# A change to a kernel

A Trainium2 kernel in raw Bass. Each change is traced through the code before it is run; then its result is given, and at the end why.

## The inputs

The reference program's inputs, by name, type and shape:

~~~text
L0_attn_x: float32 [4, 1024, 256]
L0_attn_miu_x: float32 [1, 1, 256]
L0_attn_lam: float32 [5, 1, 1, 256]
L0_attn_A: float32 [256, 160]
L0_attn_Bp: float32 [5, 32, 256]
L0_attn_td_miu: float32 [1, 1, 256]
L0_attn_tdA: float32 [256, 64]
L0_attn_tdB: float32 [64, 256]
L0_attn_u: float32 [4, 64]
L0_attn_Wk: float32 [256, 256]
L0_attn_Wv: float32 [256, 256]
L0_attn_Wr: float32 [256, 256]
L0_attn_Wo: float32 [256, 256]
L0_attn_Wg1: float32 [256, 160]
L0_attn_Wg2: float32 [160, 256]
L0_attn_gamma: float32 [256]
L0_attn_beta: float32 [256]
L0_ffn_Wr: float32 [256, 8]
L0_ffn_br: float32 [8]
L0_ffn_W1: float32 [8, 256, 512]
L0_ffn_b1: float32 [8, 512]
L0_ffn_W2: float32 [8, 512, 256]
L0_ffn_b2: float32 [8, 256]
~~~

## The kernel

This version passes the check below. Parts that the changes do not touch are left out, as marked.

~~~python
from contextlib import ExitStack
import numpy as np
import concourse.bass as bass
from concourse import mybir
F32 = mybir.dt.float32
F32R = mybir.dt.float32r
I32 = mybir.dt.int32
U32 = mybir.dt.uint32
ALU = mybir.AluOpType
ACT = mybir.ActivationFunctionType
AX = mybir.AxisListType
P = 128
NB, T, C = 4, 1024, 256
TOK = NB * T
CC = C // P
HEAD = 64
H2 = P // HEAD
NT = TOK // P
NCH = T // P
HID, E = 512, 8
HC = HID // P
# ... lines 22 to 28 left out
LEVELS = [0, 1, 2, 4, 8, 16]
UB = NB // 2
UN = UB * P
# ... lines 32 to 38 stand in the diff
NCONST = 3 * P
# ... lines 40 to 46 stand in the diff
NLEV = len(LEVELS)
NPAIR = NLEV + 2
LSTEP = 512 // (CC * UB)
NGROW = 7
NJ = 2 * NB
# ... lines 52 to 55 left out
def nth(u, c, n):
    return 2 * n + u + 1 if c == 0 else 5 * seq(u, c) + n + 1
def program(nc, io):
    with ExitStack() as ctx:
        def sb(name, shape, dt=F32):
            return ctx.enter_context(nc.sbuf_tensor(name, shape, dt))
        xnT = sb("xnT", [P, CC, NB, T + 1])
        w1 = sb("w1", [P, E * CC * HID])
        w2 = sb("w2", [P, E * HC * C])
        b1c = sb("b1c", [P, E * HC])
# ... lines 66 to 72 left out
        gab = sb("gab", [P, 2, C])
        con = sb("con", [P, NCONST])
        msk = sb("msk", [P, len(LEVELS), LEAF], U32)
# ... lines 76 to 81 stand in the diff
        cd = sb("cd", [P, 2, NS, UN])
        mix = sb("mix", [P, 3, CC, UB, P])
        ba = sb("ba", [P, CC, UB, P])
        R = sb("R", [P, 2, CC, UB, P])
# ... lines 86 to 96 left out
        Kt, zT = yn, sq
        res = sb("res", [P, 2, UB, C])
        xs = sb("xs", [P, 2, C])
# ... lines 100 to 106 stand in the diff
        PS = [ctx.enter_context(nc.psum_tensor(f"PS{n}", [P, 512], F32)) for n in range(4)]
        YB = ctx.enter_context(nc.psum_tensor("YB", [P, 1024], F32))
        G = PS[0:2]
        FA, FB = PS[2], PS[3]
        LL = ctx.enter_context(nc.psum_tensor("LL", [P, 1024], F32))
# ... lines 112 to 131 stand in the diff
        def flat(a):
            return a.rearrange("p b n -> p (b n)")
        def flat4(a):
# ... lines 135 to 137 left out
        def bcast(a, n):
            return a.rearrange("p (g o) -> p g o", o=1).broadcast_to([a.shape[0], a.shape[1], n])
# ... lines 140 to 142 left out
        rout = aT1[:, 0:NROUTE]
        xall = w1[:, 0:NT * C].rearrange("p (n c) -> p n c", n=NT)
        xxb = [D[:, u, :].rearrange("p (c n) -> p c n", c=CC) for u in range(2)]
        xtok = w2[:, 0:NT * C].rearrange("p (n c) -> p n c", n=NT)
        codes_f = [t[:, :, :, :, :].rearrange("p u c b n -> p (u c b n)")[:, 0:TC5] for t in (R, K)]
        cdf = cd[:, :, :, :].rearrange("p u s n -> p (u s n)")
        codes_h = [cdf[:, 2 * u * TC5:(2 * u + 1) * TC5] for u in range(2)]
        codes_l = [cdf[:, (2 * u + 1) * TC5:(2 * u + 2) * TC5] for u in range(2)]
        lgs = hs[:, 0:NT * E]
# ... lines 152 to 158 stand in the diff
        xres = io["x"].rearrange("(u b k p) c -> k u p b c", u=2, b=UB, k=NCH)
# ... lines 160 to 165 stand in the diff
            return xnT[:, :, j // 2, 512 * (j % 2) + shift:512 * (j % 2) + shift + 512]
        def moments_of(j):
            h = j % 2
# ... lines 169 to 171 left out
        def pair_of(j):
            return G if j % 2 == 0 else [FA, FB]
        def kept(d, j, t):
            return d[:, TC5 * (4 * j + t):TC5 * (4 * j + t + 1)]
        def xunit(u, c, shift):
            return xnT[:, :, UB * u:UB * (u + 1), c * P + shift:c * P + shift + P]
        def mixture(u, c, n):
            if (u, c) == (1, 0):
                return (yn, z, sq)[n % 3][:, :, :].rearrange("p b n -> p (b n)").rearrange("p (c b n) -> p c b n", c=CC, b=UB)
            return mix[:, n % 3, :, :, :]
        def mixed_in(u, c, n, cc):
            return mixture(u, c, n)[:, cc, :, :].rearrange("p b n -> p (b n)")
        def steps(u, c):
            if (u, c) == (1, 0):
                return xs[:, :, :].rearrange("p t c -> p (t c)").rearrange("p (c b n) -> p c b n", c=CC, b=UB)
# ... lines 187 to 191 left out
        def bank(u, c, name):
            return [FA, FB][USE[name] % 2] if (u, c) == (1, 0) else G[(USE[name] + u) % 2]
        def setup_done(eng):
            eng.wait_ge(s["sc"], NJ)
            eng.wait_ge(s["hm"], NJ)
            eng.wait_ge(s["h"], NJ)
            eng.wait_ge(s["hi"], NJ)
            eng.wait_ge(s["lo"], NJ)
            eng.wait_ge(s["ls"], 1)
        def tensor_program(pe):
            def ln_transpose(j):
                pe.wait_ge(s["xna"], j + 1)
                pe.wait_ge(s["xnd"], j + 1)
                if j == 0:
                    pe.wait_ge(s["c1"], 80)
                elif j > 1:
                    pe.wait_ge(s["sc"], j - 1)
                for cc in range(CC):
                    for t in range(4):
                        i1 = pe.transpose(pair_of(j)[cc][:, P * t:P * (t + 1)], xtok[:, 4 * j + t, cc * P:(cc + 1) * P], ident)
                i1.then_inc(s["tr"])
            def ln_logits(j):
# ... lines 214 to 218 left out
                i1.then_inc(s["lg"])
            def ln_codes(j):
                pe.wait_ge(s["xx"], j + 1)
# ... lines 222 to 228 left out
                i1.then_inc(s["hm"])
            def counts():
                oh = flat(res[:, 0, :, :])[:, 256:512]
# ... lines 232 to 237 stand in the diff
                    pe.wait_ge(s[f"cr{u}"], CRN * (c + 1))
                    if q > 1:
                        pe.wait_ge(s["r"], q)
                    elif q:
                        pe.wait_ge(s["step"], 9)
# ... lines 243 to 245 left out
                elif n == 2:
                    pe.wait_ge(s["m"], nth(u, c, 1))
                elif n == 3:
                    pe.wait_ge(s["d"], q + 1)
                else:
                    pe.wait_ge(s["m"], nth(u, c, 3))
# ... lines 252 to 255 left out
            def decay_down(u, c):
                q = seq(u, c)
                pe.wait_ge(s["x"], nth(u, c, 0))
                pe.wait_ge(s["m"], nth(u, c, 0))
# ... lines 260 to 275 left out
            def key(u, c):
                q = seq(u, c)
                pe.wait_ge(s["x"], nth(u, c, 1))
                pe.wait_ge(s["m"], nth(u, c, 2))
                project(u, c, "k", wk, 1).then_inc(s["km"])
            def value(u, c):
                q = seq(u, c)
                pe.wait_ge(s["x"], nth(u, c, 2))
# ... lines 284 to 289 left out
            def receptance(u, c):
                q = seq(u, c)
                pe.wait_ge(s["x"], nth(u, c, 3))
                pe.wait_ge(s["v"], q + 1)
                project(u, c, "r", wr, 3).then_inc(s["rm"])
            def gate_down(u, c):
                q = seq(u, c)
                pe.wait_ge(s["x"], nth(u, c, 4))
                pe.wait_ge(s["m"], nth(u, c, 4))
# ... lines 299 to 353 left out
            def read_out(u, c, b):
                q = seq(u, c)
                if b == 0:
                    pe.wait_ge(s["spread"], q + 1)
                    pe.wait_ge(s["v"], q + 1)
                    if q > 1:
# ... lines 360 to 365 stand in the diff
                    for h in range(H2):
                        i1 = pe.matmul(Y[:, at + HEAD * h:at + HEAD * (h + 1)], AT[:, u, h, cc, b, :],
                                       V[:, u, b, cc * P + h * HEAD:cc * P + (h + 1) * HEAD], start=False, stop=(h == H2 - 1))
# ... lines 369 to 388 left out
            def gated_back(u, c):
                pe.wait_ge(s["z"], seq(u, c) + 1)
                for b in range(UB):
                    for cc in range(CC):
                        i1 = pe.transpose(Y[:, b * C + cc * P:b * C + (cc + 1) * P], z[:, b, cc * P:(cc + 1) * P], ident)
# ... lines 394 to 399 left out
                i1.then_inc(s["om"])
            number = {}
# ... lines 402 to 407 stand in the diff
                    pe.wait_ge(s["fh"], f)
                for cc in range(CC):
                    i1 = pe.transpose(FA[:, cc * P:(cc + 1) * P], xs[:, f % 2, cc * P:(cc + 1) * P], ident)
                i1.then_inc(s["fxt"])
                number[f] = pe.value_load(expert[0:1, f:f + 1], min_val=0, max_val=E - 1)
            def hidden(f):
                pe.wait_ge(s["fx"], f + 1)
                if f:
                    pe.wait_ge(s["fy"], f)
                else:
                    pe.wait_ge(s["ew1"], 144)
                for cc in range(CC):
                    i1 = pe.matmul(FB[:, :], xsT[:, cc, :], w1[:, bass.ds(number[f] * (CC * HID) + cc * HID, HID)], start=(cc == 0), stop=(cc == 1))
                i1.then_inc(s["fhm"])
            def hidden_back(f):
                pe.wait_ge(s["fhc"], f + 1)
                for k in range(HC):
                    i1 = pe.transpose(FA[:, k * P:(k + 1) * P], hs[:, k * P:(k + 1) * P], ident)
                i1.then_inc(s["fht"])
            def down(f):
                pe.wait_ge(s["fh"], f + 1)
                if f == 0:
                    pe.wait_ge(s["ew2"], 128)
                for k in range(HC):
                    i1 = pe.matmul(FB[:, 0:C], hsT[:, k, :], w2[:, bass.ds(number[f] * (HC * C) + k * C, C)], start=(k == 0), stop=(k == HC - 1))
                i1.then_inc(s["fym"])
            for j in range(NJ + 1):
                if j < NJ:
# ... lines 436 to 446 left out
            mixed(1, 0, 1)
            decay_down(0, 0)
# ... lines 449 to 462 stand in the diff
            level(0, 0, 0)
            value(1, 0)
# ... lines 465 to 475 left out
            for c in range(NCH - 1):
                f = FPT * c
                key_back(0, c)
                mixed(0, c + 1, 0)
                tokens(f)
# ... lines 481 to 495 left out
                tokens(f + 1)
# ... lines 497 to 588 left out
        def vector_program(dve):
            def moments(j):
                st, mv, rs, nm = moments_of(j)
# ... lines 592 to 594 left out
                i1.then_inc(s["bn"])
                dve.wait_ge(s["bn"], j + 1)
                if j > 1:
                    dve.wait_ge(s["xna"], j - 1)
                for t in range(4):
                    i1 = dve.bn_aggr(mv[:, t, :], st[:, t, :])
                i1.then_inc(s["ag"])
                dve.wait_ge(s["ag"], j + 1)
                dve.tensor_scalar(rs, mv[:, :, 1], EPS_LN, None, ALU.add).then_inc(s["ve"])
            def normalise(j):
                st, mv, rs, nm = moments_of(j)
                dve.wait_ge(s["rs"], j + 1)
                dve.scalar_tensor_tensor(nm, mv[:, :, 0], -1.0, rs, ALU.mult, ALU.mult).then_inc(s["nm"])
                for t in (2, 3):
                    i1 = dve.tensor_scalar(xtok[:, 4 * j + t, :], xall[:, 4 * j + t, :], mv[:, t, 0:1], rs[:, t:t + 1], ALU.subtract, ALU.mult)
                i1.then_inc(s["xnd"])
            def shifted(j):
                dve.wait_ge(s["tc"], j + 1)
                dve.wait_ge(s["sc"], j + 1)
                for cc in range(CC):
                    i1 = dve.scalar_tensor_tensor(xxb[j % 2][:, cc, :], xrow(j, 0)[:, cc, :], cvec(MX, cc), xxb[j % 2][:, cc, :], ALU.mult, ALU.add)
                i1.then_inc(s["xx"])
            def low_codes(j):
                dve.wait_ge(s["hi"], j + 1)
                if j > 1:
                    dve.wait_ge(s[f"cl{j % 2}"], CSN * (j // 2))
                dve.tensor_tensor(codes_l[j % 2].bitcast(F32R), codes_f[j % 2], codes_h[j % 2], ALU.subtract).then_inc(s["lo"])
            def logits():
                dve.wait_ge(s["lg"], NJ)
                dve.tensor_tensor(Lg, L[0][:, 0:NT * E].rearrange("p (t e) -> p t e", e=E),
                                  brr[:, :].rearrange("p (o e) -> p o e", o=1).broadcast_to([P, NT, E]), ALU.add).then_inc(s["ls"])
            def weights():
                dve.wait_ge(s["c2"], 80)
                dve.tensor_copy(bst[:, :, :], braw).then_inc(s["step"])
                dve.wait_ge(s["step"], 1)
                at = slice(2 * LORA, 4 * LORA)
                dve.tensor_tensor(bst[at, :, :], braw[at, :, :], bst[at, :, :].bitcast(F32), ALU.subtract).then_inc(s["bst"])
            def centred():
# ... lines 633 to 635 left out
                dve.tensor_reduce(mwv, wv3, AX.X, ALU.add).then_inc(s["step"])
                dve.wait_ge(s["step"], 2)
                dve.tensor_scalar(mwv, mwv, 1.0 / HEAD, None, ALU.mult).then_inc(s["step"])
                dve.wait_ge(s["step"], 3)
                dve.tensor_tensor(wv3, wv3, bcast(mwv, HEAD), ALU.subtract).then_inc(s["wvc"])
            def area(n):
                return flat(res[:, n // 2, :, :])[:, 256 * (n % 2):256 * (n % 2) + 256].rearrange("p (t e) -> p t e", e=E)
            ex, oh, pre, tot = (area(n) for n in range(4))
# ... lines 644 to 647 left out
            def step(n, i1):
                i1.then_inc(s["step"])
                dve.wait_ge(s["step"], n)
            def probabilities():
                dve.wait_ge(s["ls"], 1)
                step(4, dve.tensor_reduce(m1, Lg, AX.X, ALU.max))
                dve.tensor_tensor(ex, Lg, bcast(m1, E), ALU.subtract).then_inc(s["step"])
                dve.wait_ge(s["exp"], 1)
                step(6, dve.tensor_reduce(m1, ex, AX.X, ALU.add))
                dve.reciprocal(m1, m1).then_inc(s["step"])
                dve.wait_ge(s["step"], 7)
                dve.tensor_tensor(ex, ex, bcast(m1, E), ALU.mult).then_inc(s["ve"])
                dve.wait_ge(s["ve"], NJ + 1)
                dve.tensor_reduce(prob[:, :], ex, AX.X, ALU.max).then_inc(s["ve"])
                dve.wait_ge(s["ve"], NJ + 2)
                dve.tensor_tensor(oh, ex, bcast(prob[:, :], E), ALU.is_equal).then_inc(s["ve"])
                dve.wait_ge(s["ve"], NJ + 3)
                dve.wait_ge(s["c2"], 80)
                dve.tensor_tensor(oh, oh, rank8, ALU.mult).then_inc(s["ve"])
                dve.wait_ge(s["ve"], NJ + 4)
                dve.tensor_reduce(m1, oh, AX.X, ALU.max).then_inc(s["ve"])
                dve.wait_ge(s["ve"], NJ + 5)
                dve.tensor_tensor(oh, rank8, bcast(m1, E), ALU.is_equal).then_inc(s["step"])
            def totals_of_tiles():
                dve.wait_ge(s["cnt"], 1)
                dve.tensor_copy(pre, FA[:, 0:NT * E].rearrange("p (t e) -> p t e", e=E))
                step(9, dve.tensor_copy(tot, FB[:, 0:NT * E].rearrange("p (t e) -> p t e", e=E)))
                for e in range(E):
                    i1 = dve.tensor_tensor_scan(ex[:, :, e], tot[:, :, e], tot[:, :, e], 0.0, ALU.add, ALU.bypass)
                step(10, i1)
            def tiles_of_experts():
                cnt = ex[:, NT - 1, :]
                cmp = lgs.rearrange("p (e j) -> p e j", e=E)
                tile_at = rout[:, TILE_AT:TILE_AT + E * NT].rearrange("p (e j) -> p e j", e=E)
                step(11, dve.tensor_tensor(cmp, bcast(cnt, NT), tile_at, ALU.is_gt))
                step(12, dve.tensor_reduce(tl, cmp, AX.X, ALU.add))
                step(13, dve.tensor_tensor_scan(en, tl, tl, 0.0, ALU.add, ALU.bypass))
                step(14, dve.tensor_tensor(tl, en, tl, ALU.subtract))
                step(15, dve.tensor_scalar(tl, tl, float(P), None, ALU.mult))
            def places():
                step(16, dve.tensor_tensor(pre, pre, ex, ALU.add))
                step(17, dve.tensor_tensor(pre, pre, tot, ALU.subtract))
                step(18, dve.tensor_tensor(pre, pre, tl.rearrange("p (o e) -> p o e", o=1).broadcast_to([P, NT, E]), ALU.add))
            def slots():
# ... lines 692 to 697 stand in the diff
                ef = small[0:1, 0:FT]
                dve.wait_ge(s["slot"], 1)
                step(21, dve.tensor_tensor(w2c, tno, en[0:1, 0:E - 1].rearrange("p (o e) -> p o e", o=1).broadcast_to([1, FT, E - 1]), ALU.is_ge))
                step(22, dve.tensor_reduce(ef, w2c, AX.X, ALU.add))
                dve.tensor_copy(expert[:, :], ef).then_inc(s["ex"])
            def difference(u, c):
                q = seq(u, c)
                dve.tensor_tensor(steps(u, c), xunit(u, c, 0), xunit(u, c, 1), ALU.subtract).then_inc(s["ba"])
            def mixed(u, c, n):
                q = seq(u, c)
                dve.wait_ge(s["mm"], nth(u, c, n))
# ... lines 709 to 723 left out
                for cc in range(CC):
                    i1 = dve.scalar_tensor_tensor(
                        mixed_in(u, c, n, cc), bk[:, cc * UN:(cc + 1) * UN], cvec(LAM + CC * n, cc),
                        steps(u, c)[:, cc, :, :].rearrange("p b n -> p (b n)"), ALU.add, ALU.mult)
                i1.then_inc(s["m"])
            def added(u, c, n):
                dve.wait_ge(s["m"], nth(u, c, n))
                buf = mixture(u, c, n)
                dve.tensor_tensor(buf, buf, xunit(u, c, 1), ALU.add).then_inc(s["x"])
            def key(u, c):
# ... lines 734 to 738 left out
                dve.scalar_tensor_tensor(flat4(K[:, u]), D[:, u, 0:COLS], 1.0, bank(u, c, "k")[:, :], ALU.min, ALU.mult).then_inc(s["k"])
# ... lines 740 to 756 left out
            def grow(u, c, B, i):
# ... lines 758 to 772 left out
                dve.tensor_tensor(totals(u, 2 * B), tt[:, :, 0], tt[:, :, 1], ALU.mult).then_inc(s["gr"])
# ... lines 774 to 778 left out
            def decay_state(u, c):
# ... lines 780 to 783 left out
                for h in range(H2):
                    rows = slice(HEAD * h, HEAD * (h + 1))
                    Sh = S[rows, u, :, HEAD * h:HEAD * (h + 1)].rearrange("p (b c) i -> p c b i", b=UB)
                    for cc in range(CC):
                        i1 = dve.tensor_tensor(Sh[:, cc], Sh[:, cc], bcast(tot_[rows, cc * UB:(cc + 1) * UB], HEAD), ALU.mult)
                i1.then_inc(s["S_dec"])
            def add_state(u, c):
# ... lines 791 to 793 left out
                for h in range(H2):
                    rows = slice(HEAD * h, HEAD * (h + 1))
                    Sh = S[rows, u, :, HEAD * h:HEAD * (h + 1)]
                    i1 = dve.tensor_tensor(Sh, Sh, heads(BB[rows, 0:UB * CC * HEAD]), ALU.add)
                i1.then_inc(s["S_new"])
            def variance(u, c):
                q = seq(u, c)
                dve.wait_ge(s["sq"], q + 1)
                dve.tensor_reduce(gv, heads(flat(sq)), AX.X, ALU.add).then_inc(s["va"])
                dve.wait_ge(s["va"], q + 1)
                dve.tensor_scalar(gv, gv, 1.0 / HEAD, EPS_GN, ALU.mult, ALU.add).then_inc(s["gv"])
            def normed(u, c):
# ... lines 806 to 808 left out
                dve.tensor_tensor(heads(flat(yn)), heads(Y[:, :]), bcast(gy, HEAD), ALU.mult).then_inc(s["yg"])
            def affine(u, c):
                q = seq(u, c)
                dve.wait_ge(s["yg"], q + 1)
                dve.tensor_tensor(yn[:, :, :], yn[:, :, :], gab[:, 0:1, :].broadcast_to([P, UB, C]), ALU.mult).then_inc(s["ym"])
                dve.wait_ge(s["ym"], q + 1)
                dve.tensor_tensor(yn[:, :, :], yn[:, :, :], gab[:, 1:2, :].broadcast_to([P, UB, C]), ALU.add).then_inc(s["yb"])
            def gated(u, c):
# ... lines 817 to 819 left out
                dve.tensor_tensor(flat(z), flat(yn), BB[:, :], ALU.mult).then_inc(s["z"])
            def out(u, c):
                dve.wait_ge(s["om"], seq(u, c) + 1)
                dve.wait_ge(s[f"res{u}"], 16 * (c + 1))
                r2 = flat(res[:, u, :, :])
                dve.tensor_tensor(r2, r2, BB[:, :], ALU.add).then_inc(s["o"])
# ... lines 826 to 837 stand in the diff
                return i1
            dve.wait_ge(s["z_pool"], 1)
            dve.wait_ge(s["c1"], 80)
            dve.tensor_scalar(omx, vec[:, MX:MX + CC], -1.0, 1.0, ALU.mult, ALU.add).then_inc(s["omx"])
            moments(0)
            for j in range(NJ):
# ... lines 844 to 846 left out
                if j + 1 < NJ:
# ... lines 848 to 854 left out
            shifted(NJ - 1)
            low_codes(NJ - 2)
            logits()
            low_codes(NJ - 1)
            probabilities()
            difference(0, 0)
            totals_of_tiles()
            tiles_of_experts()
            places()
            slots()
# ... lines 865 to 892 stand in the diff
            levels(0, 0, 2, 3, 4, 5)
            grow(0, 0, 32, 5)
            grow(0, 0, 64, 6)
# ... lines 896 to 913 stand in the diff
                level(1, c, 5)
                grow(1, c, 16, 4)
                normed(0, c)
                expert_out(f + 1)
                grow(1, c, 32, 5)
                gated(0, c)
# ... lines 920 to 928 stand in the diff
                key(1, c + 1)
# ... lines 930 to 938 stand in the diff
                level(0, c + 1, 5)
                grow(0, c + 1, 16, 4)
# ... lines 941 to 946 left out
            c, f = NCH - 1, FPT * (NCH - 1)
# ... lines 948 to 973 left out
            for b in range(NB):
                sums(b, range(0, 4))
                sums(b, range(4, NCH - 1)).then_inc(s["fs"])
# ... lines 977 to 983 left out
        def scalar_program(act):
            def normalise(j):
                st, mv, rs, nm = moments_of(j)
                act.wait_ge(s["nm"], j + 1)
                for t in range(2):
                    i1 = act.activation(xtok[:, 4 * j + t, :], xall[:, 4 * j + t, :], ACT.Identity, bias=nm[:, t:t + 1], scale=rs[:, t:t + 1])
                i1.then_inc(s["xna"])
            def columns(j):
                act.wait_ge(s["tr"], j + 1)
# ... lines 993 to 995 left out
                if j > 1:
                    act.wait_ge(s["hm"], j - 1)
                for cc in range(CC):
                    i1 = act.activation(xxb[j % 2][:, cc, :], pair_of(j)[cc][:, :], ACT.Copy, scale=omx[:, cc:cc + 1])
                i1.then_inc(s["sc"])
            def codes(j):
                act.wait_ge(s["hm"], j + 1)
                if j > 1:
                    act.wait_ge(s["lo"], j - 1)
# ... lines 1005 to 1008 left out
                act.activation(codes_h[j % 2].bitcast(F32R), codes_f[j % 2], ACT.Copy).then_inc(s["hi"])
            def exponentials():
                ex = flat(res[:, 0, :, :])[:, 0:256]
                act.wait_ge(s["step"], 5)
                act.activation(ex, ex, ACT.Exp).then_inc(s["exp"])
# ... lines 1014 to 1080 left out
            def squares(u, c):
# ... lines 1082 to 1085 left out
                act.activation(flat(sq), Y[:, :], ACT.Square).then_inc(s["sq"])
            def gated_back(u, c):
                act.wait_ge(s["zt"], seq(u, c) + 1)
                act.activation(flat(zT), Y[:, :], ACT.Copy).then_inc(s["zc"])
            number = {}
            def tokens(f):
                act.wait_ge(s["fxt"], f + 1)
                if f:
                    act.wait_ge(s["fhm"], f)
                act.activation(xsT[:, :, :].rearrange("p c n -> p (c n)"), FA[:, 0:C], ACT.Copy).then_inc(s["fx"])
                number[f] = act.value_load(expert[0:1, f:f + 1], min_val=0, max_val=E - 1)
            def hidden(f):
                act.wait_ge(s["fhm"], f + 1)
                if f:
                    act.wait_ge(s["fht"], f)
                act.activation(hs[:, :], FB[:, :], ACT.Copy).then_inc(s["fhc"])
            def rectified(f):
                act.wait_ge(s["fht"], f + 1)
                if f:
                    act.wait_ge(s["fym"], f)
                for k in range(HC):
                    i1 = act.activation(hsT[:, k, :], FA[:, k * P:(k + 1) * P], ACT.Relu, bias=b1c[:, bass.ds(number[f] * HC + k, 1)])
                i1.then_inc(s["fh"])
            for dst, src in ((con[:, :], io["con"]), (vec[:, :], io["vec"]), (brr[:, :], io["br"].partition_broadcast(P)),
                             (wrt, io["Wr"].rearrange("(c p) n -> p c n", p=P)),
                             (wA, io["A"].rearrange("(c p) n -> p c n", p=P))):
                act.dma_start(dst, src).then_inc(s["c1"], 16)
            for q in range(4):
                act.dma_start(braw[LORA * q:LORA * (q + 1), :, :], io["Bp"].rearrange("s r c -> r s c")).then_inc(s["c2"], 16)
            act.dma_start(rout, io["rout"]).then_inc(s["c2"], 16)
            act.wait_ge(s["c1"], 80)
            act.wait_ge(s["omx"], 1)
# ... lines 1118 to 1125 left out
            act.wait_ge(s["hi"], NJ)
# ... lines 1127 to 1145 left out
            act.wait_ge(s["z_pool"], 4)
            spread(0, 0)
            act.wait_ge(s["ex"], 1)
            for c in range(NCH - 1):
# ... lines 1150 to 1165 left out
                if c == 0:
                    act.wait_ge(s["z_pool"], 5)
# ... lines 1168 to 1177 left out
                tokens(f + 3)
# ... lines 1179 to 1182 left out
                tokens(f + 4)
# ... lines 1184 to 1191 left out
            c, f = NCH - 1, FPT * (NCH - 1)
            bonus(1, c)
            tokens(f)
# ... lines 1195 to 1198 left out
            tokens(f + 1)
            hidden(f + 1)
            rectified(f + 1)
            tokens(f + 2)
# ... lines 1203 to 1205 left out
            tokens(f + 3)
# ... lines 1207 to 1214 left out
        def gpsimd_program(pool):
            def inverse_deviation(j):
                rs = moments_of(j)[2]
                pool.wait_ge(s["ve"], j + 1)
                pool.tensor_tensor(rs, rs, mhalf[:, 0:1].broadcast_to([P, 4]), ALU.pow).then_inc(s["rs"])
# ... lines 1220 to 1232 stand in the diff
                pool.tensor_tensor(yn[:, :, :], yn[:, :, :], gab[:, 0:1, :].broadcast_to([P, UB, C]), ALU.mult).then_inc(s["ym"])
                pool.wait_ge(s["ym"], q + 1)
                pool.tensor_tensor(yn[:, :, :], yn[:, :, :], gab[:, 1:2, :].broadcast_to([P, UB, C]), ALU.add).then_inc(s["yb"])
            pool.memset(mhalf, -0.5)
            pool.memset(xnT[:, :, :, 0:1], 0.0).then_inc(s["z_pool"])
            pool.memset(hsT[:, :, :], 0.0).then_inc(s["z_pool"])
            pool.wait_ge(s["z_pool"], 2)
            pool.memset(S[:, :, :, :], 0.0)
            pool.memset(AP_[:, :, :, :, :], 0.0).then_inc(s["z_pool"])
# ... lines 1242 to 1281 stand in the diff
            def keep_codes(j):
                if j < NJ - 1:
                    sp.wait_ge(s["hi"], j + 1)
                    for t in range(4):
                        sp.dma_start(kept(cdh_d, j, t), codes_h[j % 2][LORA * t:LORA * (t + 1), :]).then_inc(s[f"ch{j % 2}"], 16)
                sp.wait_ge(s["lo"], j + 1)
                for t in range(4):
                    sp.dma_start(kept(cdl_d, j, t), codes_l[j % 2][LORA * t:LORA * (t + 1), :]).then_inc(s[f"cl{j % 2}"], 16)
            def codes(u, c):
                q = seq(u, c)
                if c:
                    sp.wait_ge(s["mm"], nth(u, c - 1, 4))
                for k in range(4):
                    src = (cdl_d if k % 2 else cdh_d).rearrange("r (s b t) -> r s b t", s=NS, b=NB)
# ... lines 1296 to 1298 left out
                if c:
                    sp.wait_ge(s[f"st{u}"], 16 * c)
                sp.dma_start(res[:, u, :, :], xres[c, u, :, :, :]).then_inc(s[f"res{u}"], 16)
# ... lines 1302 to 1321 stand in the diff
            for dst, src in (
                    (tdA[:, :, :], io["tdA"].rearrange("(c p) n -> p c n", p=P)), (tdB[:, :], io["tdB"]),
                    (wk[:, :, :], io["WkT"].rearrange("(c p) n -> p c n", p=P)),
                    (wv[:, :, :], io["WvT"].rearrange("(c p) n -> p c n", p=P)),
                    (wr[:, :, :], io["WrT"].rearrange("(c p) n -> p c n", p=P)),
                    (wg1[:, :, :], io["Wg1"].rearrange("(c p) n -> p c n", p=P)),
                    (wo[:, :, :], io["WoT"].rearrange("(c p) n -> p c n", p=P)),
                    (wg2[:, 0, :], io["Wg2"][0:P, :]), (wg2[0:GR - P, 1, :], io["Wg2"][P:GR, :]),
# ... lines 1330 to 1396 stand in the diff
            for b in range(NB):
                sp.dma_start(fa[:, b, :, :], adr[b, :, 0:NCH - 1, :]).then_inc(s[f"fa{b}"], 16)
            for b in range(NB):
                sp.wait_ge(s["fs"], b + 1)
                sp.dma_start(odr[b, :, 0:NCH - 1, :], fa[:, b, :, :]).then_inc(s["out"], 16)
            for u in range(2):
                sp.wait_ge(s["fl"], u + 1)
                sp.dma_start(odr[UB * u:UB * (u + 1), :, NCH - 1, :].rearrange("b p c -> p b c"), res[:, u, :, :]).then_inc(s["out"], 16)
            sp.wait_ge(s["out"], 16 * (NB + 2))
# ... lines 1406 to 1410 left out
def constants():
    con = np.zeros((P, NCONST), np.float32)
    con[:, IDN:IDN + P] = np.eye(P)
    a = np.arange(P)
    rout = np.zeros((P, NROUTE), np.float32)
    con[:, TRI:TRI + P] = a[:, None] < a[None]
# ... lines 1417 to 1423 stand in the diff
        at = (s == t) if B == 0 else (s // (2 * B) == t // (2 * B)) & (s % (2 * B) < B) & (t % (2 * B) >= B)
        msk[:, n, 0:LEAF if B == 0 else LEAF // 2] = at if B == 0 else at.reshape(P, -1, 2, B)[:, :, 1].reshape(P, LEAF // 2)
    return con, rout, msk
def kernel(**inp):
    import concourse.bacc as _bacc
    from concourse.bass_utils import run_bass_kernel_spmd as _run
    g = {k.replace("L0_attn_", "a_").replace("L0_ffn_", "f_"): np.asarray(v) for k, v in inp.items()}
    con, rout, msk = constants()
    col = lambda v: v.reshape(-1, CC, P).transpose(2, 0, 1).reshape(P, -1)
    vec = np.concatenate([col(g[n]) for n in ("a_miu_x", "a_td_miu", "a_u", "a_lam")], axis=1)
    arrays = {
        "x": g["a_x"].reshape(TOK, C), "con": con, "rout": rout, "msk": msk, "vec": vec,
# ... lines 1436 to 1439 left out
        "W1": g["f_W1"], "W2": g["f_W2"], "b1c": g["f_b1"].reshape(E * HC, P).T, "b2": g["f_b2"].reshape(E * C),
    }
    arrays = {k: np.ascontiguousarray(v) for k, v in arrays.items()}
    nc = _bacc.Bacc("TRN2", target_bir_lowering=False, num_devices=1)
    io = {k: nc.dram_tensor(f"in_{k}", v.shape, mybir.dt.from_np(v.dtype), kind="ExternalInput").ap()
          for k, v in arrays.items()}
    io["out"] = nc.dram_tensor("out", (TOK, C), F32, kind="ExternalOutput").ap()
    program(nc, io)
    r = _run(nc, [{f"in_{k}": v for k, v in arrays.items()}], core_ids=[0])
    return r.results[0]["out"].reshape(NB, T, C)
~~~

## The check

Each version is built for the chip and then run in the instruction-level simulator with its race detector on. The run must end, and the outputs must be finite and agree with the reference within bounds. A version can fail by a data race, a semaphore race, a deadlock, NaN or inf, wrong values, a read of memory that it has not written, or a refusal by the build. The simulator fills memory that was never written with NaN and refuses most reads of bytes that still belong to an earlier tile.

## Change 1, to the kernel above

~~~diff
--- before.py
+++ after.py
@@ -32,7 +32,6 @@
 NU = 2 * NCH
 FT = (TOK + E * (P - 1)) // P
 FPT = FT // (NCH - 1)
-ZT = -(-FT // NB) + (-(-FT // NB)) % 2
 MX, TDM, UU, LAM = [CC * n for n in range(4)]
 NVEC = LAM + CC * NS
 IDN, TRI, ONE = 0, P, 2 * P
@@ -40,7 +39,10 @@
 RANK8 = 0
 TILE_AT = RANK8 + E * NT
 TILE_NO = TILE_AT + E * NT
-NROUTE = TILE_NO + FT * (E - 1)
+IOTA = TILE_NO + FT * (E - 1)
+ROW = IOTA + P
+SPARE = ROW + NT
+NROUTE = SPARE + 1
 CODES = NS * TOK
 COLS = CC * UN
 CHUNK_TOT = sum(COLS // B for B in (1, 2, 4, 8, 16, 32, 64))
@@ -76,6 +78,11 @@
         brr = sb("brr", [P, E])
         S = sb("S", [P, 2, UB * CC, P])
         slot = sb("slot", [P, NT], I32)
+        place = sb("place", [P, 2, NT], I32)
+        placef = sb("placef", [P, 2, NT])
+        src_row = sb("src_row", [P, FT], I32)
+        dst_row = sb("dst_row", [P, FT], I32)
+        spare = sb("spare", [P, FT])
         prob = sb("prob", [P, NT])
         expert = sb("expert", [1, FT], I32)
         small = sb("small", [P, 96])
@@ -100,7 +107,7 @@
         xsT = sb("xsT", [P, CC, P])
         hs = sb("hs", [P, HID])
         hsT = sb("hsT", [P, HC, P])
-        ys = sb("ys", [P, C])
+        ys = sb("ys", [P, 2, C])
         b2t = sb("b2t", [P, 2, C])
         gn2 = sb("gn2", [P, 2, UB * GROUPS])
         gv, gy = (gn2[:, n, :] for n in range(2))
@@ -112,20 +119,20 @@
         L = [LL[:, 0:512], LL[:, 512:1024]]
         pairs = LL[:, :].rearrange("p (g n) -> p g n", n=LSTEP)
         Y, BB = YB[:, 0:512], YB[:, 512:1024]
-        xs_d = nc.dram_tensor("xs_d", [NB * ZT * P, C], F32, kind="Internal").ap()
-        ys_d = nc.dram_tensor("ys_d", [FT * P, C], F32, kind="Internal").ap()
+        xn_d = nc.dram_tensor("xn_d", [1 + TOK, C], F32, kind="Internal").ap()
+        ys_d = nc.dram_tensor("ys_d", [1 + TOK + P, C], F32, kind="Internal").ap()
         cdh_d = nc.dram_tensor("cdh_d", [LORA, CODES], F32, kind="Internal").ap()
         cdl_d = nc.dram_tensor("cdl_d", [LORA, CODES], F32, kind="Internal").ap()
         at_d = nc.dram_tensor("at_d", [TOK, C], F32, kind="Internal").ap()
         s = {n: ctx.enter_context(nc.semaphore("s_" + n)) for n in (
-            "c1 c2 w x0 x1 x2 x3 x4 x5 x6 x7 zero ch0 ch1 cl0 cl1 z_pool omx bn ag ve rs nm xna xnd tr tc sc lg xx hm h hi lo "
+            "c1 c2 w x0 x1 x2 x3 x4 x5 x6 x7 xk ch0 ch1 cl0 cl1 z_pool omx bn ag ve rs nm xna xnd tr tc sc lg xx hm h hi lo "
             "ls bst wvc ew1 ew2 "
-            "step exp cnt slot scat ex "
+            "step exp cnt slot ohp inv srow drow ex "
             "cr0 cr1 "
             "ba mm m x tA tw tB d km k vm v rm r gm tg "
             "ku lev a gr big spread "
             "kT kt y sq S_dec sm S_new gg va gv gy yg ym yb z zt zc om res0 res1 o st0 st1 "
-            "xs0 xs1 b20 b21 fxt fx fhm fhc fht fh fym fy ys "
+            "xs0 xs1 b20 b21 fxt fx fhm fhc fht fh fym fy ys0 ys1 "
             "fg0 fg1 fg2 fg3 fa0 fa1 fa2 fa3 fs fl out").split()}
         def cvec(col, cc):
             return vec[:, col + cc:col + cc + 1]
@@ -152,7 +159,6 @@
         wA = tg[:, 0, :, :].rearrange("p r n -> p (r n)")[:, 0:CC * GR].rearrange("p (c n) -> p c n", c=CC)
         wrt = hs[:, 256:256 + CC * E].rearrange("p (c n) -> p c n", c=CC)
         braw = mix[:, :, :, :, :].rearrange("p s c b n -> p (s c b n)")[:, 0:NS * C].rearrange("p (s n) -> p s n", s=NS)
-        zsrc = hsT[:, :, :].rearrange("p (o h) n -> p o (h n)", o=1)
         mhalf = small[:, 59:60]
         omx = small[:, 56:58]
         xdr = io["x"].rearrange("(j t p) c -> j p t c", j=NJ, t=4)
@@ -160,6 +166,10 @@
         aout = at_d.rearrange("(u b k p) c -> k u p b c", u=2, b=UB, k=NCH)
         adr = at_d.rearrange("(b k p) c -> b p k c", b=NB, p=P)
         odr = io["out"].rearrange("(b k p) c -> b p k c", b=NB, p=P)
+        xkr = xn_d[1:1 + TOK, :].rearrange("(j t p) c -> j p t c", j=NJ, t=4)
+        ysr = ys_d[1:1 + TOK, :].rearrange("(b k p) c -> b p k c", b=NB, p=P)
+        at_row = w1[:, 0:NT * P].rearrange("p (t n) -> p t n", n=P)
+        at_tile = w1[:, NT * P:NT * (P + FT)].rearrange("p (t f) -> p t f", f=FT)
         fg = w1[:, 0:NT * C].rearrange("p (b k c) -> p b k c", b=NB, c=C)
         fa = w2[:, 0:NB * (NCH - 1) * C].rearrange("p (b k c) -> p b k c", b=NB, c=C)
         def xrow(j, shift):
@@ -232,6 +242,13 @@
                 pe.wait_ge(s["step"], 8)
                 pe.matmul(FA[:, 0:NT * E], con[:, TRI:TRI + P], oh, start=True, stop=True)
                 pe.matmul(FB[:, 0:NT * E], con[:, ONE:ONE + P], oh, start=True, stop=True).then_inc(s["cnt"])
+            def rows_of_tiles(g):
+                pe.wait_ge(s["slot"], 6)
+                pe.wait_ge(s["ohp"], g + 1)
+                for t in range(8 * g, 8 * g + 8):
+                    i1 = pe.matmul(Y[:, 0:FT], at_row[:, t, :], at_tile[:, t, :], start=(t == 0), stop=(t == NT - 1))
+                if g == 3:
+                    i1.then_inc(s["inv"])
             def mixed(u, c, n):
                 q = seq(u, c)
                 if n == 0:
@@ -360,6 +377,8 @@
                         pe.wait_ge(s["S_new"], q - 1)
                     if q:
                         pe.wait_ge(s["zc"], q)
+                    else:
+                        pe.wait_ge(s["drow"], 2)
                 for cc in range(CC):
                     at = b * C + cc * P
                     pe.matmul(Y[:, at:at + P], R[:, u, cc, b, :], S[:, u, b * CC + cc, :], start=True, stop=False)
@@ -402,6 +421,7 @@
             def tokens(f):
                 pe.wait_ge(s[f"xs{f % 2}"], 16 * (f // 2 + 1))
                 if f == 0:
+                    pe.wait_ge(s["ex"], 1)
                     pe.wait_ge(s["r"], 2)
                     pe.wait_ge(s["tg"], 2)
                 else:
@@ -449,14 +469,18 @@
             decay_down(1, 0)
             mixed(0, 0, 2)
             decay_up(0, 0)
+            rows_of_tiles(0)
             mixed(1, 0, 2)
             decay_up(1, 0)
             key(0, 0)
+            rows_of_tiles(1)
             mixed(0, 0, 3)
             key(1, 0)
+            rows_of_tiles(2)
             mixed(1, 0, 3)
             pe.wait_ge(s["wvc"], 1)
             value(0, 0)
+            rows_of_tiles(3)
             mixed(0, 0, 4)
             receptance(0, 0)
             pe.wait_ge(s["z_pool"], 4)
@@ -692,6 +716,27 @@
                 step(19, dve.tensor_tensor(pre, pre, oh, ALU.mult))
                 step(20, dve.tensor_reduce(m1, pre, AX.X, ALU.add))
                 dve.tensor_copy(slot[:, :], m1).then_inc(s["slot"])
+            def places_of_tiles():
+                dve.wait_ge(s["slot"], 1)
+                dve.wait_ge(s["xna"], NJ)
+                dve.tensor_scalar(place[:, 0, :], slot[:, :], 7, None, ALU.logical_shift_right).then_inc(s["slot"])
+                dve.tensor_scalar(place[:, 1, :], slot[:, :], P - 1, None, ALU.bitwise_and).then_inc(s["slot"])
+                dve.wait_ge(s["slot"], 3)
+                dve.tensor_copy(placef[:, :, :], place[:, :, :]).then_inc(s["slot"])
+                dve.wait_ge(s["slot"], 4)
+                iota = rout[:, IOTA:IOTA + FT].rearrange("p (o f) -> p o f", o=1).broadcast_to([P, NT, FT])
+                dve.tensor_tensor(at_tile, iota, bcast(placef[:, 0, :], FT), ALU.is_equal).then_inc(s["slot"])
+                dve.wait_ge(s["slot"], 5)
+                dve.tensor_tensor(at_tile, at_tile, bcast(rout[:, ROW:ROW + NT], FT), ALU.mult).then_inc(s["slot"])
+            def at_rows(g):
+                iota = rout[:, IOTA:IOTA + P].rearrange("p (o n) -> p o n", o=1).broadcast_to([P, 8, P])
+                dve.tensor_tensor(at_row[:, 8 * g:8 * g + 8, :], iota, bcast(placef[:, 1, 8 * g:8 * g + 8], P), ALU.is_equal).then_inc(s["ohp"])
+            def rows_of_tiles():
+                dve.wait_ge(s["inv"], 1)
+                dve.tensor_copy(src_row[:, :], Y[:, 0:FT]).then_inc(s["srow"])
+                dve.tensor_scalar(spare[:, :], Y[:, 0:FT], 0.0, rout[:, SPARE:SPARE + 1], ALU.is_equal, ALU.mult).then_inc(s["drow"])
+                dve.wait_ge(s["drow"], 1)
+                dve.tensor_tensor(dst_row[:, :], spare[:, :], Y[:, 0:FT], ALU.add).then_inc(s["drow"])
             def experts_of_tiles():
                 tno = rout[0:1, TILE_NO:TILE_NO + FT * (E - 1)].rearrange("p (j e) -> p j e", e=E - 1)
                 w2c = flat(res[0:1, 1, :, :])[:, 0:FT * (E - 1)].rearrange("p (j e) -> p j e", e=E - 1)
@@ -826,12 +871,12 @@
             def expert_out(f):
                 dve.wait_ge(s["fym"], f + 1)
                 dve.wait_ge(s[f"b2{f % 2}"], 16 * (f // 2 + 1))
-                if f:
-                    dve.wait_ge(s["ys"], 16 * f)
-                dve.tensor_tensor(ys[:, :], FB[:, 0:C], b2t[:, f % 2, :], ALU.add).then_inc(s["fy"])
+                if f > 1:
+                    dve.wait_ge(s[f"ys{f % 2}"], 16 * (f // 2))
+                dve.tensor_tensor(ys[:, f % 2, :], FB[:, 0:C], b2t[:, f % 2, :], ALU.add).then_inc(s["fy"])
             def sums(b, ks):
                 dve.wait_ge(s[f"fa{b}"], 16)
-                dve.wait_ge(s[f"fg{b}"], 16 * NCH)
+                dve.wait_ge(s[f"fg{b}"], 16)
                 for k in ks:
                     n = b * NCH + k
                     i1 = dve.scalar_tensor_tensor(fa[:, b, k, :], fg[:, b, k, :], prob[:, n:n + 1], fa[:, b, k, :], ALU.mult, ALU.add)
@@ -865,28 +910,34 @@
             setup_done(dve)
             mixed(0, 0, 0)
             added(0, 0, 0)
-            experts_of_tiles()
             difference(1, 0)
             mixed(1, 0, 0)
             added(1, 0, 0)
+            places_of_tiles()
             mixed(0, 0, 1)
             added(0, 0, 1)
+            at_rows(0)
             mixed(1, 0, 1)
             added(1, 0, 1)
+            at_rows(1)
             mixed(0, 0, 2)
             added(0, 0, 2)
             key(0, 0)
+            at_rows(2)
             mixed(1, 0, 2)
             added(1, 0, 2)
             mixed(0, 0, 3)
             added(0, 0, 3)
+            at_rows(3)
             key(1, 0)
+            experts_of_tiles()
             mixed(1, 0, 3)
             added(1, 0, 3)
             dve.wait_ge(s["z_pool"], 4)
             levels(0, 0, 0)
             mixed(0, 0, 4)
             added(0, 0, 4)
+            rows_of_tiles()
             levels(0, 0, 1)
             mixed(1, 0, 4)
             added(1, 0, 4)
@@ -896,18 +947,23 @@
             for c in range(NCH - 1):
                 f = FPT * c
                 mixed(0, c + 1, 0)
+                added(0, c + 1, 0)
                 mixed(0, c + 1, 1)
+                added(0, c + 1, 1)
                 level(1, c, 0)
                 mixed(0, c + 1, 2)
+                added(0, c + 1, 2)
                 levels(1, c, 1)
                 key(0, c + 1)
                 decay_state(0, c)
                 levels(1, c, 2)
                 add_state(0, c)
                 mixed(0, c + 1, 3)
+                added(0, c + 1, 3)
                 expert_out(f)
                 levels(1, c, 3)
                 mixed(0, c + 1, 4)
+                added(0, c + 1, 4)
                 level(1, c, 4)
                 grow(1, c, 8, 3)
                 variance(0, c)
@@ -920,9 +976,12 @@
                 grow(1, c, 64, 6)
                 out(0, c)
                 mixed(1, c + 1, 0)
+                added(1, c + 1, 0)
                 mixed(1, c + 1, 1)
+                added(1, c + 1, 1)
                 levels(0, c + 1, 0)
                 mixed(1, c + 1, 2)
+                added(1, c + 1, 2)
                 levels(0, c + 1, 1)
                 expert_out(f + 2)
                 decay_state(1, c)
@@ -930,9 +989,11 @@
                 levels(0, c + 1, 2)
                 add_state(1, c)
                 mixed(1, c + 1, 3)
+                added(1, c + 1, 3)
                 levels(0, c + 1, 3)
                 expert_out(f + 3)
                 mixed(1, c + 1, 4)
+                added(1, c + 1, 4)
                 level(0, c + 1, 4)
                 grow(0, c + 1, 8, 3)
                 variance(1, c)
@@ -1220,13 +1281,23 @@
             def difference(u, c):
                 pool.wait_ge(s["m"], nth(u, c, 0) - 1)
                 pool.tensor_tensor(ba[:, :, :, :], xunit(u, c, 0), xunit(u, c, 1), ALU.subtract).then_inc(s["ba"])
-            def added(u, c, n):
-                pool.wait_ge(s["m"], nth(u, c, n))
-                buf = mixture(u, c, n)
-                pool.tensor_tensor(buf, buf, xunit(u, c, 1), ALU.add).then_inc(s["x"])
             def deviation(u, c):
                 pool.wait_ge(s["gv"], seq(u, c) + 1)
                 pool.tensor_tensor(gy, gv, mhalf[:, 0:1].broadcast_to([P, UB * GROUPS]), ALU.pow).then_inc(s["gy"])
+            def tokens(f):
+                if f == 0:
+                    pool.wait_ge(s["srow"], 1)
+                    pool.wait_ge(s["xk"], 16 * (NJ + 1))
+                if f > 1:
+                    pool.wait_ge(s["fxt"], f - 1)
+                else:
+                    pool.wait_ge(s["m"], nth(1, 0, 4))
+                pool.indirect_dma_start(xs[:, f % 2, :], None, xn_d, bass.IndirectOffsetOnAxis(src_row[:, f:f + 1], 0)).then_inc(s[f"xs{f % 2}"], 16)
+            def expert_rows(f):
+                if f == 0:
+                    pool.wait_ge(s["drow"], 2)
+                pool.wait_ge(s["fy"], f + 1)
+                pool.indirect_dma_start(ys_d, bass.IndirectOffsetOnAxis(dst_row[:, f:f + 1], 0), ys[:, f % 2, :], None).then_inc(s[f"ys{f % 2}"], 16)
             def affine(u, c):
                 q = seq(u, c)
                 pool.wait_ge(s["yg"], q + 1)
@@ -1242,40 +1313,41 @@
             pool.memset(aT, 0.0).then_inc(s["z_pool"])
             for j in range(NJ):
                 inverse_deviation(j)
-            pool.wait_ge(s["slot"], 1)
-            pool.wait_ge(s["zero"], 64)
-            pool.wait_ge(s["xna"], NJ)
-            pool.wait_ge(s["xnd"], NJ)
-            for t in range(NT):
-                pool.indirect_dma_start(xs_d, bass.IndirectOffsetOnAxis(slot[:, t:t + 1], 0), xtok[:, t, :], None).then_inc(s["scat"], 16)
             pool.wait_ge(s["ex"], 1)
+            pool.wait_ge(s["ohp"], 4)
+            pool.wait_ge(s["drow"], 2)
             pool.memset(aT1, 0.0).then_inc(s["z_pool"])
+            difference(0, 1)
+            tokens(0)
+            tokens(1)
             for c in range(NCH - 1):
-                difference(0, c + 1)
-                added(0, c + 1, 0)
-                added(0, c + 1, 1)
-                added(0, c + 1, 2)
-                added(0, c + 1, 3)
-                added(0, c + 1, 4)
+                f = FPT * c
+                tokens(f + 2)
+                expert_rows(f)
+                tokens(f + 3)
                 deviation(0, c)
+                difference(1, c + 1)
                 affine(0, c)
-                difference(1, c + 1)
-                added(1, c + 1, 0)
-                added(1, c + 1, 1)
-                added(1, c + 1, 2)
-                added(1, c + 1, 3)
-                added(1, c + 1, 4)
+                expert_rows(f + 1)
+                tokens(f + 4)
+                expert_rows(f + 2)
+                tokens(f + 5)
+                expert_rows(f + 3)
+                tokens(f + 6)
                 deviation(1, c)
+                if c + 2 < NCH:
+                    difference(0, c + 2)
                 affine(1, c)
-            c = NCH - 1
+                expert_rows(f + 4)
+            c, f = NCH - 1, FPT * (NCH - 1)
+            tokens(f + 2)
+            expert_rows(f)
             deviation(0, c)
+            tokens(f + 3)
+            expert_rows(f + 1)
+            expert_rows(f + 2)
+            expert_rows(f + 3)
             deviation(1, c)
-            pool.wait_ge(s["ys"], 16 * FT)
-            pool.wait_ge(s["fhm"], FT)
-            for b in range(NB):
-                for k in range(NCH):
-                    n = b * NCH + k
-                    pool.indirect_dma_start(fg[:, b, k, :], None, ys_d, bass.IndirectOffsetOnAxis(slot[:, n:n + 1], 0)).then_inc(s[f"fg{b}"], 16)
         def sync_program(sp):
             def load(j):
                 sp.dma_start(xall[:, 4 * j:4 * j + 4, :], xdr[j, :, :, :]).then_inc(s[f"x{j}"], 16)
@@ -1302,20 +1374,11 @@
             def store(u, c):
                 sp.wait_ge(s["o"], seq(u, c) + 1)
                 sp.dma_start(aout[c, u, :, :, :], res[:, u, :, :]).then_inc(s[f"st{u}"], 16)
-            def tokens(f):
-                if f > 1:
-                    sp.wait_ge(s["fxt"], f - 1)
-                else:
-                    sp.wait_ge(s["m"], nth(1, 0, 4))
-                sp.dma_start(xs[:, f % 2, :], xs_d[f * P:(f + 1) * P, :]).then_inc(s[f"xs{f % 2}"], 16)
             def bias(f):
                 if f > 1:
                     sp.wait_ge(s["fy"], f - 1)
                 e = sp.value_load(expert[0:1, f:f + 1], min_val=0, max_val=E - 1)
                 sp.dma_start(b2t[:, f % 2, :], io["b2"][bass.ds(e * C, C)].partition_broadcast(P)).then_inc(s[f"b2{f % 2}"], 16)
-            def expert_rows(f):
-                sp.wait_ge(s["fy"], f + 1)
-                sp.dma_start(ys_d[f * P:(f + 1) * P, :], ys[:, :]).then_inc(s["ys"], 16)
             sp.wait_ge(s["z_pool"], 2)
             for j in range(NJ):
                 load(j)
@@ -1330,67 +1393,55 @@
                     (gab[:, 0, :], io["gamma"].partition_broadcast(P)), (gab[:, 1, :], io["beta"].partition_broadcast(P)),
                     (msk[:, :, :], io["msk"])):
                 sp.dma_start(dst, src).then_inc(s["w"], 16)
-            for b in range(NB):
-                sp.dma_start(xs_d[b * ZT * P:(b + 1) * ZT * P, :].rearrange("(p a r) c -> p a (r c)", a=ZT // 2, r=2),
-                             zsrc.broadcast_to([P, ZT // 2, 2 * C])).then_inc(s["zero"], 16)
+            sp.dma_start(xn_d[0:1, :], hsT[0:1, 0:CC, :]).then_inc(s["xk"], 16)
             for j in range(NJ):
+                sp.wait_ge(s["xna"], j + 1)
+                sp.wait_ge(s["xnd"], j + 1)
+                sp.dma_start(xkr[j, :, :, :], xtok[:, 4 * j:4 * j + 4, :]).then_inc(s["xk"], 16)
                 keep_codes(j)
             for u in range(2):
                 sp.wait_ge(s[f"ch{u}"], CSN * NB)
                 sp.wait_ge(s[f"cl{u}"], CSN * NB)
             codes(0, 0)
             codes(1, 0)
-            sp.wait_ge(s["xna"], NJ)
-            sp.wait_ge(s["xnd"], NJ)
             sp.dma_start(b1c[:, :], io["b1c"]).then_inc(s["ew1"], 16)
+            sp.wait_ge(s["xk"], 16 * (NJ + 1))
+            sp.wait_ge(s["tr"], NJ)
+            for e in range(E):
+                sp.dma_start(w2[:, e * HC * C:(e + 1) * HC * C].rearrange("p (c n) -> p c n", c=HC),
+                             io["W2"][e].rearrange("(c p) n -> p c n", p=P)).then_inc(s["ew2"], 16)
+            sp.wait_ge(s["inv"], 1)
             for e in range(E):
                 sp.dma_start(w1[:, e * CC * HID:(e + 1) * CC * HID].rearrange("p (c n) -> p c n", c=CC),
                              io["W1"][e].rearrange("(c p) n -> p c n", p=P)).then_inc(s["ew1"], 16)
             codes(0, 1)
-            sp.wait_ge(s["scat"], 16 * NT)
-            tokens(0)
-            for e in range(E):
-                sp.dma_start(w2[:, e * HC * C:(e + 1) * HC * C].rearrange("p (c n) -> p c n", c=HC),
-                             io["W2"][e].rearrange("(c p) n -> p c n", p=P)).then_inc(s["ew2"], 16)
             sp.wait_ge(s["ex"], 1)
             for c in range(NCH - 1):
                 f = FPT * c
                 rows(0, c)
                 bias(f)
-                tokens(f + 1)
                 bias(f + 1)
                 codes(1, c + 1)
-                expert_rows(f)
-                tokens(f + 2)
                 bias(f + 2)
-                expert_rows(f + 1)
-                tokens(f + 3)
                 bias(f + 3)
                 if c + 2 < NCH:
                     codes(0, c + 2)
                 store(0, c)
                 rows(1, c)
-                expert_rows(f + 2)
-                tokens(f + 4)
                 bias(f + 4)
-                expert_rows(f + 3)
-                tokens(f + 5)
-                expert_rows(f + 4)
                 store(1, c)
             c, f = NCH - 1, FPT * (NCH - 1)
             rows(0, c)
             bias(f)
-            tokens(f + 1)
             bias(f + 1)
-            expert_rows(f)
-            tokens(f + 2)
             bias(f + 2)
-            expert_rows(f + 1)
-            tokens(f + 3)
             bias(f + 3)
-            expert_rows(f + 2)
             rows(1, c)
-            expert_rows(f + 3)
+            sp.wait_ge(s["fhm"], FT)
+            for u in range(2):
+                sp.wait_ge(s[f"ys{u}"], 16 * ((FT + 1 - u) // 2))
+            for b in range(NB):
+                sp.dma_start(fg[:, b, :, :], ysr[b, :, :, :]).then_inc(s[f"fg{b}"], 16)
             sp.wait_ge(s["fym"], FT)
             sp.wait_ge(s["st0"], 16 * c)
             sp.wait_ge(s["st1"], 16 * c)
@@ -1417,7 +1468,10 @@
     con[:, ONE:ONE + P] = 1
     rout[:, RANK8:RANK8 + NT * E] = np.tile(E - np.arange(E), NT)
     rout[:, TILE_AT:TILE_AT + E * NT] = np.tile(P * np.arange(NT), E)
-    rout[:, TILE_NO:] = np.repeat(np.arange(FT), E - 1)
+    rout[:, TILE_NO:IOTA] = np.repeat(np.arange(FT), E - 1)
+    rout[:, IOTA:ROW] = a
+    rout[:, ROW:SPARE] = 1 + P * np.arange(NT) + a[:, None]
+    rout[:, SPARE] = 1 + TOK + a
     msk = np.zeros((P, len(LEVELS), LEAF), np.uint32)
     s, t = (a % LEAF)[:, None], np.arange(LEAF)[None]
     for n, B in enumerate(LEVELS):
~~~

### Trace

1. The hunks in order.
- Constants: `ZT` goes; `IOTA`, `ROW`, `SPARE` extend `NROUTE`.
- SBUF: `place`, `placef`, `src_row`, `dst_row`, `spare` are new; `ys` is doubled.
- DRAM: `xs_d` becomes `xn_d` (1+TOK rows); `ys_d` becomes 1+TOK+P rows.
- Semaphores: `zero`, `scat`, `ys` go; `xk`, `ohp`, `inv`, `srow`, `drow`, `ys0`, `ys1` come.
- Views: `zsrc` goes; `xkr`, `ysr`, `at_row`, `at_tile` (both in `w1`) come.
- PE: `rows_of_tiles(g)` accumulates in `Y`; `read_out` and `tokens` gain waits.
- DVE: `places_of_tiles`, `at_rows`, `rows_of_tiles` come; `experts_of_tiles` moves later; all `added` calls are on DVE.
- Pool: token gathers and expert-row scatters, moved `difference` calls.
- SP: copies `xtok` to `xn_d`, reorders the W1/W2 loads, loads `fg` with plain DMAs.
- `constants()`: `rout` columns.

2. Sizes. FT = (4096+1016)//128 = 39 and FPT = 5. IOTA = 512+273 = 785, ROW = 913, SPARE = 945, NROUTE = 946. `AT[:, u, h, cc, b, :]` gives 2·2·2·128 = 1024 columns per unit, so `aT1[:, 0:NROUTE]` fits if `aT1` is unit 1's half; its definition is left out. `at_row` takes w1 columns 0..4095 and `at_tile` 4096..5343 of 8192. `Y[:, 0:39]` is inside one bank. New SBUF is 256+256+3·156+1024 = 2004 bytes; the total cannot be formed. Counting the printed semaphore names gives 120, under the 256 on the core, of which some are reserved.

3. Is the inversion right? Slot n becomes tile n>>7 and row n&127, both integer operations on int32 tiles. The Trainium skill's page on scalar operands says shifts and AND are exact on raw bits, with a raw immediate. `at_row[k,t,m]` is 1 where m is the token's row; `at_tile[k,t,f]` is 1+128t+k at its tile. The sum over k and t is 1+token, or 0 for an empty slot. `xkr` starts at row 1 with order (j t p), which matches. Row 0 comes from `hsT`, zeroed before `sp.wait_ge(s["z_pool"], 2)`. Values reach 4096, exact in fp32.

4. The `slot` counts: 1 in `slots`, 2 and 3 for shift and AND, 4 for `placef`, 5 and 6 for `at_tile`. Each dependent step waits for its predecessor, and PE waits for 6. `ohp` runs 1..4 with `pe.wait_ge(s["ohp"], g + 1)`. All increments are DVE's, so no wait has two sources.

5. Does `at_tile` overwrite live `xall`? ACT's reads are covered by `dve.wait_ge(s["xna"], NJ)`; DVE's own reads precede `xnd`, which leads through `tr` to the `sc` waited in `setup_done`. W1 loads later wait for `inv`, carried by the last matmul of g = 3, and matmuls complete in order. W2 loads wait for `xk` = 144 and `tr` = 8, so both readers of `xtok` are done.

6. `Y`: `start=(t == 0)` clears its bank only once, then 31 matmuls accumulate, interleaved with work elsewhere. `bank()` names only G, FA and FB. Other projection lines are partly left out. `read_out(0,0)` has `pe.wait_ge(s["drow"], 2)`, after all three DVE reads of `Y`. Earlier users of YB precede `setup_done`, which precedes slot 6. The new PSUM operations take one PSUM tensor input each.

7. PE/DVE cycles at start. `rows_of_tiles(0)` needs `at_rows(0)`, after `mixed(0,0,1)`, issued earlier on PE. g=1 needs `at_rows(1)`, after `added(1,0,1)`. g=2 follows PE `key(0,0)` and needs DVE `key(0,0)`. g=3 needs `at_rows(3)`, after `added(0,0,3)`, whose matmul is earlier. DVE `rows_of_tiles` stands before `levels(0, 0, 1)`, and `inv` precedes PE `mixed(0,0,4)`. No cycle.

8. `rout` is overwritten by Pool's `memset(aT1, 0.0)`. Its readers are closed by `ex`, `ohp` 4 and `drow` 2. `expert` is read on PE after its new `ex` wait, and on ACT and SP after theirs. Whether `en` in `small` survives until the later `experts_of_tiles` depends on left-out definitions; no printed new line writes `small` in between.

9. `added` on DVE: `x` rises in the order of `nth`, 5·seq+n+1, as before. `difference(0,1)` waits m ≥ 10; `difference(1,1)` waits m ≥ 15, which `mixed(0,1,4)` gives before `variance(0,0)`. `difference(0,c+2)` waits for `mixed(1,c+1,4)`, before `variance(1,c)`. `ba` is free each time.

10. Pool gathers: tokens 0,1, then 2..6 in c = 0, 17..21 in c = 3, 32..36 in c = 6, then 37,38. `fxt` ≥ f-1 frees the half of `xs`, and m ≥ 10 ends its use as `steps(1,0)`. `xk` is waited only at its total of 144, so no partial count is trusted.

11. Pool order against DVE: `expert_rows(f)` before `deviation(0,c)` matches `expert_out(f)` before `variance(0,c)`; `affine(0,c)` before `expert_rows(f+1)` matches `normed(0,c)` before `expert_out(f+1)`; `expert_rows(f+3)` before `deviation(1,c)` matches too. `tokens(f+6)` needs PE `tokens(f+4)` before unit 1's normalisation, and the tail needs `expert_out(38)` before DVE waits on `gy` for (1,7). Those positions are left out.

12. `ys`: DVE waits `ys{f%2}` ≥ 16·(f//2) for f > 1: f=2 waits 16, f=20 waits 160, f=38 waits 304, each exactly the earlier scatters of that parity. One DMA per semaphore is in flight. The final waits are 320 and 304, that is 20 and 19 scatters. `fg` then loads once `fhm` is 39; all rows 1..4096 were written.

13. Do scatters hit one row twice? Inside one DMA no: empties go to 4097+p, at most 4224 of 4225 rows. Across DMAs f and f+1, two tiles empty at one partition both write row 4097+p. f follows f-2 through `ys`, but nothing waits f-1. The Trainium skill says two DMAs on one queue are not ordered. This is a genuine unordered overlap if both tiles have such empties. Those rows are never read, since `ysr` covers 1..4096, so no value can suffer. Whether the detector resolves an indirect DMA to actual rows is not shown; a whole-tensor view would already have objected to the 32 unordered scatters into `xs_d`.

14. The row 0 DMA has a [1,256] destination and a [1,2,128] source: equal counts, unequal dims. The skill mentions DMAs whose two sides split dims differently, so the hardware takes it; a builder shape check is not shown. `rectified(0)` rewrites `hsT` only after `xk`, through `tokens(0)`, `fxt` and `fht`.

15. Weighing: arithmetic, counts and visible orders close. The first risk is the spare-row overlap of step 13, then the hidden tail order, then the shape in step 14. The riskiest access feeding the output, the first `xn_d` gather, is closed by `pool.wait_ge(s["xk"], 16 * (NJ + 1))`. A pass is the likelier forecast, with a DRAM race report as the main alternative.

Verdict before the run: it passes the check (chance of passing: 62 in 100).

### Result

The version failed with a data race.

~~~text
RaceCondition: Single-core race (core 0)
WRITE(ys_d) without proper synchronization with prior op WRITE(ys_d) that updates s_ys1 to 16, but this WRITE only waited on s_ys1 >= 0. Both are SDMA packets (numbered per (queue, engine) ring, over the whole run, in the order their producers registered them): prior is packet #5 on SWDGE queue 0 (qPoolDynamic) engine 15; current is packet #7 on SWDGE queue 0 (qPoolDynamic) engine 15: same ring (engine 15), but no packet from #5 up to (not including) #7 carries DMB or WB, and a bit on the later packet itself orders nothing before it. Remedy: DMB or WB on the earlier packet (or one between them [cut]
Prior Instruction I-12821 :  PL DMACopy out=[dt.float32@ys_d_set:[[256, 4225], [1, 256]]] in=[dt.float32@ys_set+256:[[512, 128], [1, 256]], dt.int32@dst_row_set+1:[[39, 128], [1, 1]], R[Pool_last_index_12819]] queue=qPoolDynamic mode=Copy oob_is_err=True cce_op=AluOpType.bypass single_packet=False ant_dge_precooked=False  update:S[s_ys1]+=16
Current Instruction I-12829 :  PL DMACopy out=[dt.float32@ys_d_set:[[256, 4225], [1, 256]]] in=[dt.float32@ys_set:[[512, 128], [1, 256]], dt.int32@dst_row_set+2:[[39, 128], [1, 1]], R[Pool_last_index_12827]] queue=qPoolDynamic mode=Copy oob_is_err=True cce_op=AluOpType.bypass single_packet=False ant_dge_precooked=False  update:S[s_ys0]+=16
~~~

## Trying a fix

Step 13 named this overlap: the prior write, `dst_row_set+1` adding to `s_ys1`, is f = 1, and the current one, `dst_row_set+2` adding to `s_ys0`, is f = 2. A wait in `expert_rows` for scatter f-1 orders every pair.

~~~diff
--- before.py
+++ after.py
@@ -1298,4 +1298,6 @@
                     pool.wait_ge(s["drow"], 2)
                 pool.wait_ge(s["fy"], f + 1)
+                if f:
+                    pool.wait_ge(s[f"ys{(f - 1) % 2}"], 16 * ((f + 1) // 2))
                 pool.indirect_dma_start(ys_d, bass.IndirectOffsetOnAxis(dst_row[:, f:f + 1], 0), ys[:, f % 2, :], None).then_inc(s[f"ys{f % 2}"], 16)
             def affine(u, c):
~~~

Scatter 2 now waits for `ys1` at 16, scatter 3 for `ys0` at 32, and scatter 38 for `ys1` at 304, each the total through f-1. That scatter stands earlier on Pool and depends on nothing later, so no cycle arises. The next increment of the awaited semaphore comes after the wait. No space is added. What remains is a fault this race hid, likely in the hidden tail order. Chance of passing: 82 in 100.

The patched version passed the check.

The pass confirms that ordering each scatter behind f-1 closes the race and that no deadlock or second fault remains in this check; the patched version was not run on a chip. It cures the fault: neighbouring scatters that can share a spare row are now ordered. It gives up their overlap, and Pool work behind the wait is held too. The printed code also leaves room for another mend, which was not tried: a second set of 128 spare rows for the odd tiles, since scatters f and f-2 are already ordered.

## Why change 1 failed

The deciding rule is in the Trainium skill's page on DMA and in the message: sharing a queue or an engine ring does not order one DMA's write after another's. The message offers a barrier bit on the earlier packet or one between them; an order that the kernel's own code can make is a wait for the full completion count.

Before the change two things protected `ys_d`. Each tile was stored to its own block, `ys_d[f * P:(f + 1) * P, :]`, and `dve.wait_ge(s["ys"], 16 * f)` held the next result until every earlier store had landed. Two halves of `ys` removed the second protection, and one spare row per partition, shared by all 39 tiles, removed the first.

On a chip the writes are equally unordered, but `ysr` reads only rows 1 to 4096, so this overlap cannot alter the output. Only the checker objects; no chip run was made.

The trace in hindsight. Step 13 found the pair type, "two tiles empty at one partition both write row 4097+p", and the missing wait. It then let "Those rows are never read" stand in for a pass. The stated check fails on a data race, whether or not the bytes are used.

The same step's own remark pointed the other way. The 32 unordered scatters into `xs_d` had passed, which suggests that actual rows are compared, and here actual rows can coincide. Step 15 then ranked the overlap as a mere risk. What stayed open was whether two tiles that no wait orders are empty at one partition. `FT` leaves room for 39·128 = 4992 slots against 4096 tokens, so 896 slots are empty, spread over only 128 spare rows. That count forces some tiles to share a spare row but does not force two neighbours to; the message names tiles 1 and 2 as such a pair, though it prints no row.

Step 14's doubt over the row 0 shape is closed by the patched version, which has the same DMA. Step 11's hidden tail order caused no deadlock there either.

To carry over. When a scatter sends unused elements to spare rows, check that those rows are distinct across every pair of DMAs that no completion wait orders, including neighbours on alternating semaphores. Rows that nobody reads still count as a write race for this checker.
